# Deeper pipelining of the embedding gathers and weight splits, a re-planned turn schedule, and one pair-operand copy moved between engines

A Trainium2 kernel in raw Bass, reviewed for correctness before it was run.

## The reference

~~~python
import numpy as np
import jax
import jax.numpy as jnp
def _softmax(x, axis=-1):
    return jax.nn.softmax(x, axis=axis)
def _gelu(x):
    return jax.nn.gelu(x, approximate=True)
def _silu(x):
    return jax.nn.silu(x)
def _sigmoid(x):
    return jax.nn.sigmoid(x)
def _layernorm(x, axis=-1, eps=1e-05):
    m = jnp.mean(x, axis=axis, keepdims=True)
    v = jnp.var(x, axis=axis, keepdims=True)
    return (x - m) / jnp.sqrt(v + eps)
def _scatter_add(tgt, idx, src, axis=0):
    return tgt.at[idx].add(src)
def _segment_sum(src, seg, n):
    return jax.ops.segment_sum(src, seg, n)
kernel_name = 'mk_rec_standalone_d1_rec_r8_9939aa'
def setup_inputs(seed: int=0):
    np.random.seed(seed)
    _w = jnp.asarray
    def _rec_inputs():
        import jax
        import jax.numpy as jnp
        _rk = jax.random.key(seed)
        r_x_dense = -0.00338568 + 1.0005 * jax.random.normal(jax.random.fold_in(_rk, 1), (1024, 13), jnp.float32)
        r_x_sparse = jnp.stack([jax.random.randint(jax.random.fold_in(jax.random.fold_in(_rk, 2), 0), (1024,), 6, 49999, jnp.int32), jax.random.randint(jax.random.fold_in(jax.random.fold_in(_rk, 2), 1), (1024,), 4, 49989, jnp.int32), jax.random.randint(jax.random.fold_in(jax.random.fold_in(_rk, 2), 2), (1024,), 0, 49999, jnp.int32), jax.random.randint(jax.random.fold_in(jax.random.fold_in(_rk, 2), 3), (1024,), 0, 49991, jnp.int32), jax.random.randint(jax.random.fold_in(jax.random.fold_in(_rk, 2), 4), (1024,), 1, 49996, jnp.int32), jax.random.randint(jax.random.fold_in(jax.random.fold_in(_rk, 2), 5), (1024,), 1, 6250, jnp.int32), jax.random.randint(jax.random.fold_in(jax.random.fold_in(_rk, 2), 6), (1024,), 0, 49994, jnp.int32), jax.random.randint(jax.random.fold_in(jax.random.fold_in(_rk, 2), 7), (1024,), 6, 49999, jnp.int32), jax.random.randint(jax.random.fold_in(jax.random.fold_in(_rk, 2), 8), (1024,), 0, 6250, jnp.int32), jax.random.randint(jax.random.fold_in(jax.random.fold_in(_rk, 2), 9), (1024,), 5, 49999, jnp.int32), jax.random.randint(jax.random.fold_in(jax.random.fold_in(_rk, 2), 10), (1024,), 2, 49994, jnp.int32), jax.random.randint(jax.random.fold_in(jax.random.fold_in(_rk, 2), 11), (1024,), 5, 49997, jnp.int32), jax.random.randint(jax.random.fold_in(jax.random.fold_in(_rk, 2), 12), (1024,), 0, 49999, jnp.int32), jax.random.randint(jax.random.fold_in(jax.random.fold_in(_rk, 2), 13), (1024,), 1, 49998, jnp.int32), jax.random.randint(jax.random.fold_in(jax.random.fold_in(_rk, 2), 14), (1024,), 1, 49994, jnp.int32), jax.random.randint(jax.random.fold_in(jax.random.fold_in(_rk, 2), 15), (1024,), 2, 6250, jnp.int32), jax.random.randint(jax.random.fold_in(jax.random.fold_in(_rk, 2), 16), (1024,), 4, 49999, jnp.int32), jax.random.randint(jax.random.fold_in(jax.random.fold_in(_rk, 2), 17), (1024,), 0, 6250, jnp.int32), jax.random.randint(jax.random.fold_in(jax.random.fold_in(_rk, 2), 18), (1024,), 1, 49998, jnp.int32), jax.random.randint(jax.random.fold_in(jax.random.fold_in(_rk, 2), 19), (1024,), 1, 49998, jnp.int32), jax.random.randint(jax.random.fold_in(jax.random.fold_in(_rk, 2), 20), (1024,), 2, 49998, jnp.int32), jax.random.randint(jax.random.fold_in(jax.random.fold_in(_rk, 2), 21), (1024,), 2, 49995, jnp.int32), jax.random.randint(jax.random.fold_in(jax.random.fold_in(_rk, 2), 22), (1024,), 3, 49998, jnp.int32), jax.random.randint(jax.random.fold_in(jax.random.fold_in(_rk, 2), 23), (1024,), 2, 49997, jnp.int32), jax.random.randint(jax.random.fold_in(jax.random.fold_in(_rk, 2), 24), (1024,), 9, 6250, jnp.int32), jax.random.randint(jax.random.fold_in(jax.random.fold_in(_rk, 2), 25), (1024,), 2, 49993, jnp.int32)], axis=1)
        return (r_x_dense, r_x_sparse)
    r_x_dense, r_x_sparse = _rec_inputs()
    def _L0_rec_setup():
        import jax, jax.numpy as jnp
        import numpy as np
        N_DENSE = 13
        N_FIELDS = 26
        VOCAB = 6250
        K = 64
        BATCH = 2048
        HID = N_FIELDS * (N_FIELDS - 1) // 2 + N_FIELDS * K + N_DENSE
        key = jax.random.key(seed)
        ks = jax.random.split(key, 7)
        x_dense = jax.random.normal(ks[0], (BATCH, N_DENSE), dtype=jnp.float32)
        x_sparse = jax.random.randint(ks[1], (BATCH, N_FIELDS), 0, VOCAB)
        lim_e = np.sqrt(6.0 / (VOCAB + K))
        emb_tables = jax.random.uniform(ks[2], (N_FIELDS, VOCAB, K), minval=-lim_e, maxval=lim_e, dtype=jnp.float32)
        lim1 = np.sqrt(1.0 / HID)
        w1 = jax.random.uniform(ks[3], (HID, HID), minval=-lim1, maxval=lim1, dtype=jnp.float32)
        b1 = jax.random.uniform(ks[4], (HID,), minval=-lim1, maxval=lim1, dtype=jnp.float32)
        w2 = jax.random.uniform(ks[5], (HID, 1), minval=-lim1, maxval=lim1, dtype=jnp.float32)
        b2 = jax.random.uniform(ks[6], (1,), minval=-lim1, maxval=lim1, dtype=jnp.float32)
        return {'x_dense': x_dense, 'x_sparse': x_sparse, 'emb_tables': emb_tables, 'w1': w1, 'b1': b1, 'w2': w2, 'b2': b2}
    _L0_rec_all = _L0_rec_setup()
    _L0_rec_in = {k: v for k, v in _L0_rec_all.items() if k in ('emb_tables', 'w1', 'b1', 'w2', 'b2')}
    del _L0_rec_all
    return {'r_x_dense': r_x_dense, 'r_x_sparse': r_x_sparse, 'L0_rec_emb_tables': _L0_rec_in['emb_tables'], 'L0_rec_w1': _L0_rec_in['w1'], 'L0_rec_b1': _L0_rec_in['b1'], 'L0_rec_w2': _L0_rec_in['w2'], 'L0_rec_b2': _L0_rec_in['b2']}
def reference(r_x_dense, r_x_sparse, L0_rec_emb_tables, L0_rec_w1, L0_rec_b1, L0_rec_w2, L0_rec_b2):
    import jax
    import jax.numpy as jnp
    def _L0_rec_ref(x_dense, x_sparse, emb_tables, w1, b1, w2, b2):
        import jax, jax.numpy as jnp
        import numpy as np
        N_DENSE = 13
        N_FIELDS = 26
        VOCAB = 6250
        K = 64
        BATCH = 2048
        HID = N_FIELDS * (N_FIELDS - 1) // 2 + N_FIELDS * K + N_DENSE
        B = x_dense.shape[0]
        field_idx = jnp.arange(N_FIELDS)
        sparse_embed = emb_tables[field_idx[None, :], x_sparse]
        z = sparse_embed.reshape(B, N_FIELDS * K)
        gram = jnp.einsum('bik,bjk->bij', sparse_embed, sparse_embed)
        iu, ju = jnp.triu_indices(N_FIELDS, k=1)
        inner = gram[:, iu, ju]
        dnn_in = jnp.concatenate([x_dense, z, inner], axis=-1)
        h = jax.nn.relu(dnn_in @ w1 + b1)
        out = jax.nn.sigmoid(h @ w2 + b2)
        return out
    y = _L0_rec_ref(r_x_dense, r_x_sparse, L0_rec_emb_tables, L0_rec_w1, L0_rec_b1, L0_rec_w2, L0_rec_b2)
    return y
_drawn_inputs = setup_inputs
def setup_inputs(seed=0):
    import zlib
    import numpy as np
    out = dict(_drawn_inputs(seed))
    spreads = {}
    factors = {'r_x_dense': 5.385,
     'L0_rec_emb_tables': 8.0,
     'L0_rec_w1': 6.286,
     'L0_rec_b1': 8.0,
     'L0_rec_w2': 7.992}
    for name, (base, spread) in spreads.items():
        noise = np.random.default_rng([zlib.crc32(name.encode()), seed]).standard_normal(out[name].shape)
        drawn = base * np.exp(spread * noise) if base else spread * noise
        out[name] = jnp.asarray(drawn.astype(out[name].dtype))
    for name, factor in factors.items():
        out[name] = (out[name] * factor).astype(out[name].dtype)
    return out
~~~

## The kernel before

This version passed the check below.

~~~python
import concourse.bass as bass
from concourse import mybir
from contextlib import ExitStack
def product_interaction_mlp_kernel(nc, x_dense, x_sparse, emb, w1, b1, w2, b2, out):
    fp32 = mybir.dt.float32
    f32r = mybir.dt.float32r
    i32 = mybir.dt.int32
    ALU = mybir.AluOpType
    ACT = mybir.ActivationFunctionType
    AX = mybir.AxisListType
    P = 128
    BATCH, DENSE = x_dense.shape
    FIELDS, VOCAB, K = emb.shape
    HID = w1.shape[0]
    TILES = BATCH // P
    PAIRS = FIELDS * (FIELDS - 1) // 2
    FP = FIELDS // 2
    TAIL = PAIRS + DENSE + 1
    TT = -(-TAIL // P)
    KT = FP + TT
    LAST = TAIL - (TT - 1) * P
    HALVES = 2
    CW = [502, 500]
    HW = sum(CW)
    HSTEP = HID - HW
    BATCHES = [(0, 2), (2, 4), (6, 4), (10, FP - 10)]
    GB = 16
    GBANKS = P // GB
    RAW = 6
    SPL = 4
    LEAD = 2
    XS = 4
    RR = FIELDS // 2
    STEPS = [([0], [0, 1]), ([1], [0, 1])]
    for t in range(2, TILES, 2):
        STEPS += [([t, t + 1], [0]), ([t, t + 1], [1])]
    TURNS = KT * len(STEPS)
    PIECES = [(n, k, h) for n, (_, halves) in enumerate(STEPS) for k in range(KT) for h in halves]
    LOADS = [3 if k == KT - 1 else 1 for _, k, _ in PIECES]
    def place(t, ts, os, g0, gn, r, x):
        for q, u in enumerate(ts):
            AFTER.setdefault(u, []).append(("T", t, q))
        for q, u in enumerate(os):
            AFTER.setdefault(u, []).append(("O", t, q))
        for q in range(GBANKS):
            AFTER.setdefault(g0 + q // gn, []).append(("G", t, q))
        AFTER.setdefault(r, []).append(("R", t, 0))
        AFTER.setdefault(x, []).append(("X", t, 0))
    AFTER = {}
    place(0, [-1, 1, 5, 9], [0, 2, 6, 9], 12, 8, 12, 12)
    place(1, [13, 14, 17, 20], [15, 16, 18, 20], 21, 2, 25, 26)
    place(2, [28, 29, 30, 31], [28, 29, 30, 32], 33, 2, 37, 38)
    place(3, [31, 33, 37, 40], [38, 39, 40, 41], 42, 4, 43, 44)
    place(4, [48, 49, 51, 53], [49, 50, 52, 54], 55, 1, 63, 64)
    place(5, [57, 59, 61, 63], [64, 65, 66, 67], 68, 2, 72, 73)
    place(6, [74, 76, 77, 78], [75, 77, 79, 80], 81, 1, 89, 90)
    place(7, [91, 92, 93, 94], [92, 93, 95, 96], 97, 1, 105, 106)
    ORDER = [e for u in sorted(AFTER) for e in AFTER[u]]
    def count(kinds, event):
        return sum(e[0] in kinds for e in ORDER[:ORDER.index(event) + 1])
    USES = [(*e, j) for e in ORDER if e[0] in "TXR" for j in range(2 if e[0] == "R" else 1)]
    def bank(event, j=0):
        return USES.index((*event, j)) % 2
    emb_rows = emb.rearrange("f v k -> (f v) k")
    def row_of(i):
        return sum(FIELDS - 1 - m for m in range(i))
    with ExitStack() as ctx:
        def sb(name, shape, dt):
            return ctx.enter_context(nc.sbuf_tensor(name, shape, dt))
        def pb(name):
            return ctx.enter_context(nc.psum_tensor(name, [P, 512], fp32))
        def sem(name):
            return ctx.enter_context(nc.semaphore(name))
        idx = sb("idx", [P, TILES, FIELDS], i32)
        wrap = sb("wrap", [P, TILES, FIELDS], i32)
        base = sb("base", [P, TILES, FIELDS], i32)
        ident = sb("ident", [P, P], fp32)
        dense = sb("dense", [P, TILES, DENSE], fp32)
        w2b = sb("w2b", [P, HALVES, HW], fp32)
        b2b = sb("b2b", [TILES, 1], fp32)
        z = sb("z", [P, FIELDS * K], fp32)
        x_hi = sb("x_hi", [P, XS, KT, P], f32r)
        x_lo = sb("x_lo", [P, XS, KT, P], f32r)
        pair_u = sb("pair_u", [P, FIELDS, P], f32r)
        pair_v = sb("pair_v", [P, FIELDS, P], f32r)
        gram = sb("gram", [FIELDS, P, FIELDS], fp32)
        square = sb("square", [P, FIELDS, FIELDS], fp32)
        tail = sb("tail", [P, TT * P], fp32)
        w_raw = sb("w_raw", [P, RAW, HW], fp32)
        w_hi = sb("w_hi", [P, SPL, HW], f32r)
        w_lo = sb("w_lo", [P, SPL, HW], f32r)
        weighed = sb("weighed", [P, 2, 512], fp32)
        parts = sb("parts", [P, TILES * 2 * HALVES], fp32)
        logits = sb("logits", [P, TILES], fp32)
        y = sb("y", [TILES, P], fp32)
        acc = [pb(f"acc{j}") for j in range(4)]
        ps_x = [pb(f"ps_x{j}") for j in range(2)]
        ps_g = [pb(f"ps_g{j}") for j in range(2)]
        idx_in = sem("idx_in")
        dense_in = sem("dense_in")
        w2_in = sem("w2_in")
        b2_in = sem("b2_in")
        w_in = [sem(f"w_in{j}") for j in range(RAW)]
        base_done = sem("base_done")
        ident_zero = sem("ident_zero")
        ident_done = sem("ident_done")
        idx_step = sem("idx_step")
        idx_done = sem("idx_done")
        w2_zero = sem("w2_zero")
        gathered = [sem(f"gathered{q}") for q in range(len(BATCHES))]
        transposed = sem("transposed")
        x_hi_done = sem("x_hi_done")
        x_lo_done = sem("x_lo_done")
        pairs_act = sem("pairs_act")
        pairs_dve = sem("pairs_dve")
        gram_made = sem("gram_made")
        gram_act = sem("gram_act")
        gram_dve = sem("gram_dve")
        rows_made = sem("rows_made")
        rows_done = sem("rows_done")
        tail_done = sem("tail_done")
        w_hi_done = sem("w_hi_done")
        w_lo_done = sem("w_lo_done")
        w_used = sem("w_used")
        acc_made = sem("acc_made")
        acc_read = sem("acc_read")
        sum_done = sem("sum_done")
        y_made = sem("y_made")
        y_done = sem("y_done")
        out_done = sem("out_done")
        block = ctx.enter_context(nc.Block())
        def acc_of(n, t, h, c):
            tiles, halves = STEPS[n]
            return 2 * h + c if len(tiles) == 1 else 2 * c + tiles.index(t)
        LAST_OF = {1: [3], 2: [1, 3]}
        def gram_counts(n):
            return (n + 1) // 2, n // 2
        def raw_count(m):
            return 16 * sum(LOADS[i] for i in range(m % RAW, m + 1, RAW))
        @block.sync
        def _(sp):
            sp.dma_start(idx[:], x_sparse.rearrange("(t p) f -> p t f", p=P)).then_inc(idx_in, 16)
            def load_piece(m):
                _, k, h = PIECES[m]
                cols, slot = slice(h * HSTEP, h * HSTEP + HW), m % RAW
                if m >= RAW:
                    sp.wait_ge(w_lo_done, m - RAW + 1)
                if k < KT - 1:
                    r = DENSE + P * k
                    sp.dma_start(w_raw[:, slot, :], w1[r:r + P, cols]).then_inc(w_in[slot], 16)
                else:
                    n = PAIRS - (TT - 1) * P
                    sp.dma_start(w_raw[0:n, slot, :], w1[HID - n:HID, cols]).then_inc(w_in[slot], 16)
                    sp.dma_start(w_raw[n:n + DENSE, slot, :], w1[0:DENSE, cols]).then_inc(w_in[slot], 16)
                    sp.dma_start(w_raw[n + DENSE:LAST, slot, :],
                                 b1[cols].unsqueeze(0)).then_inc(w_in[slot], 16)
            for m in range(RAW):
                load_piece(m)
            sp.dma_start(dense[:], x_dense.rearrange("(t p) d -> p t d", p=P)).then_inc(dense_in, 16)
            sp.wait_ge(w2_zero, 1)
            for h in range(HALVES):
                o = 2 if h else 0
                sp.dma_start(w2b[:, h, o:HW],
                             w2[h * HSTEP + o:h * HSTEP + HW, :].rearrange("n o -> o n")
                             .broadcast_to([P, HW - o])).then_inc(w2_in, 16)
            sp.dma_start(b2b[:], b2.unsqueeze(0).broadcast_to([TILES, 1])).then_inc(b2_in, 16)
            for m in range(RAW, len(PIECES)):
                load_piece(m)
            sp.wait_ge(y_done, 1)
            sp.dma_start(out.rearrange("(t p) o -> t (p o)", p=P), y[:]).then_inc(out_done, 16)
            sp.wait_ge(out_done, 16)
        @block.gpsimd
        def _(pool):
            nc.gpsimd.iota(base[:], pattern=[[0, TILES], [VOCAB, FIELDS]], base=0,
                           channel_multiplier=0).then_inc(base_done, 1)
            nc.gpsimd.memset(ident[:], 0.0).then_inc(ident_zero, 1)
            pool.wait_ge(ident_zero, 1)
            nc.gpsimd.affine_select(out=ident[:], in_=ident[:], compare_op=ALU.not_equal, fill=1.0, base=0,
                                    pattern=[[-1, P]], channel_multiplier=1).then_inc(ident_done, 1)
            pool.wait_ge(idx_done, 1)
            for t in range(TILES):
                for q, (first, n) in enumerate(BATCHES):
                    if t >= 1:
                        pool.wait_ge(transposed, count("TX", ("T", t - 1, q)))
                    for f in range(2 * first, 2 * (first + n)):
                        pool.indirect_dma_start(
                            out=z[:, K * f:K * (f + 1)], out_offset=None, in_=emb_rows,
                            in_offset=bass.IndirectOffsetOnAxis(ap=idx[:, t, f:f + 1], axis=0),
                        ).then_inc(gathered[q], 16)
        @block.tensor
        def _(pe):
            def bank_free(event, j=0):
                u = USES.index((*event, j))
                if u >= 2:
                    kind, t, q, i = USES[u - 2]
                    if kind == "R":
                        pe.wait_ge(rows_done, 2 * count("R", (kind, t, q)) - 1 + i)
                    else:
                        pe.wait_ge(x_lo_done, count("TX", (kind, t, q)))
            def transpose_z(t, q):
                first, n = BATCHES[q]
                pe.wait_ge(gathered[q], 16 * 2 * n * (t + 1))
                bank_free(("T", t, q))
                for j in range(n):
                    last = nc.tensor.transpose(ps_x[bank(("T", t, q))][:, P * j:P * (j + 1)],
                                               z[:, P * (first + j):P * (first + j + 1)], ident[:])
                last.then_inc(transposed, 1)
            def pair_products(t, q):
                if q == 0:
                    pe.wait_ge(pairs_act, len(BATCHES) * (t + 1))
                    pe.wait_ge(pairs_dve, len(BATCHES) * (t + 1))
                n = GBANKS * t + q
                if n >= 2:
                    pe.wait_ge(*((gram_dve, gram_counts(n - 1)[1]) if n % 2 else
                                 (gram_act, gram_counts(n - 1)[0])))
                for g in range(GB):
                    s = GB * q + g
                    last = nc.tensor.matmul(ps_g[q % 2][0:FIELDS, g * FIELDS:(g + 1) * FIELDS],
                                            pair_u[:, :, s], pair_v[:, :, s], start=True, stop=True)
                last.then_inc(gram_made, 1)
            def product_rows(t):
                pe.wait_ge(gram_act, gram_counts(GBANKS * (t + 1))[0])
                pe.wait_ge(gram_dve, gram_counts(GBANKS * (t + 1))[1])
                for j in range(2):
                    bank_free(("R", t, 0), j)
                    for i in range(RR):
                        last = nc.tensor.transpose(
                            ps_x[bank(("R", t, 0), j)][:, FIELDS * i:FIELDS * (i + 1)],
                            gram[:, :, RR * j + i], ident[0:FIELDS, 0:FIELDS])
                    last.then_inc(rows_made, 1)
            def transpose_tail(t):
                pe.wait_ge(tail_done, t + 1)
                bank_free(("X", t, 0))
                for j in range(TT):
                    last = nc.tensor.transpose(ps_x[bank(("X", t, 0))][:, P * j:P * (j + 1)],
                                               tail[:, P * j:P * (j + 1)], ident[:])
                last.then_inc(transposed, 1)
            def multiply(m):
                n, k, h = PIECES[m]
                tiles, halves = STEPS[n]
                slot = m % SPL
                rows = LAST if k == KT - 1 else P
                for q, (first, _) in enumerate(BATCHES):
                    if k == first:
                        pe.wait_ge(x_lo_done, count("TX", ("T", tiles[-1], q)))
                if k == FP:
                    pe.wait_ge(x_lo_done, count("TX", ("X", tiles[-1], 0)))
                pe.wait_ge(w_hi_done, m + 1)
                pe.wait_ge(w_lo_done, m + 1)
                for c, w in enumerate(CW):
                    cols = slice(sum(CW[:c]), sum(CW[:c]) + w)
                    for t in tiles:
                        j = acc_of(n, t, h, c)
                        if k == 0 and n >= 1:
                            pe.wait_ge(acc_read, len(acc) * (n - 1) + j + 1)
                        o = acc[j][:, 0:w]
                        hi, lo = x_hi[0:rows, t % XS, k, :], x_lo[0:rows, t % XS, k, :]
                        nc.tensor.matmul(o, hi, w_hi[0:rows, slot, cols], start=k == 0, stop=False)
                        nc.tensor.matmul(o, hi, w_lo[0:rows, slot, cols], start=False, stop=False)
                        last = nc.tensor.matmul(o, lo, w_hi[0:rows, slot, cols], start=False,
                                                stop=k == KT - 1)
                        if k == KT - 1 and j not in LAST_OF[len(halves)]:
                            last.then_inc(acc_made, 1)
                last.then_inc(w_used, 1)
            PARTS = {"T": transpose_z, "G": pair_products, "R": lambda t, _: product_rows(t),
                     "X": lambda t, _: transpose_tail(t), "O": lambda t, q: None}
            pe.wait_ge(ident_done, 1)
            m = 0
            for u in range(-1, TURNS):
                if u >= 0:
                    for _ in STEPS[u // KT][1]:
                        multiply(m)
                        m += 1
                for kind, t, q in AFTER.get(u, []):
                    PARTS[kind](t, q)
            pe.wait_ge(sum_done, 1)
            nc.tensor.transpose(ps_x[0][0:TILES, 0:P], logits[:], ident[:]).then_inc(y_made, 1)
        @block.scalar
        def _(act):
            def split_piece(m):
                slot = m % SPL
                rows = LAST if PIECES[m][1] == KT - 1 else P
                act.wait_ge(w_in[m % RAW], raw_count(m))
                if m >= SPL:
                    act.wait_ge(w_used, m - SPL + 1)
                nc.scalar.copy(w_hi[0:rows, slot, :], w_raw[0:rows, m % RAW, :]).then_inc(w_hi_done, 1)
            def high_z(t, q):
                first, n = BATCHES[q]
                act.wait_ge(transposed, count("TX", ("T", t, q)))
                nc.scalar.copy(x_hi[:, t % XS, first:first + n, :].rearrange("p k b -> p (k b)"),
                               ps_x[bank(("T", t, q))][:, 0:n * P]).then_inc(x_hi_done, 1)
            def pair_operands(t, q):
                first, n = BATCHES[q]
                if q == 0 and t >= 1:
                    act.wait_ge(gram_made, GBANKS * t)
                act.wait_ge(x_hi_done, count("TX", ("T", t, q)))
                for par in range(2):
                    f = slice(2 * first + par, 2 * (first + n), 2)
                    high = x_hi[K * par:K * (par + 1), t % XS, first:first + n, :].bitcast(fp32)
                    nc.scalar.mul(pair_v[0:K, f, :], high, 0.5)
                    last = nc.scalar.copy(pair_u[0:K, f, :], high)
                last.then_inc(pairs_act, 1)
            def read_pairs(t, q):
                if q % 2 == 0:
                    act.wait_ge(gram_made, GBANKS * t + q + 1)
                    nc.scalar.copy(gram[:, GB * q:GB * (q + 1), :].rearrange("i b j -> i (b j)"),
                                   ps_g[q % 2][0:FIELDS, 0:GB * FIELDS]).then_inc(gram_act, 1)
            def read_rows(t):
                for j in range(2):
                    act.wait_ge(rows_made, 2 * t + j + 1)
                    nc.scalar.copy(square[:, RR * j:RR * (j + 1), :].rearrange("p i j -> p (i j)"),
                                   ps_x[bank(("R", t, 0), j)][:, 0:RR * FIELDS]).then_inc(rows_done, 1)
            def high_tail(t):
                act.wait_ge(transposed, count("TX", ("X", t, 0)))
                nc.scalar.copy(x_hi[:, t % XS, FP:KT, :].rearrange("p k b -> p (k b)"),
                               ps_x[bank(("X", t, 0))][:, 0:TT * P]).then_inc(x_hi_done, 1)
            PARTS = {"T": high_z, "O": pair_operands, "G": read_pairs, "R": lambda t, _: read_rows(t),
                     "X": lambda t, _: high_tail(t)}
            m = 0
            for u in range(-1, TURNS):
                ahead = LEAD if u < 0 else len(STEPS[u // KT][1])
                for _ in range(min(ahead, len(PIECES) - m)):
                    split_piece(m)
                    m += 1
                for kind, t, q in AFTER.get(u, []):
                    PARTS[kind](t, q)
            act.wait_ge(b2_in, 16)
            act.wait_ge(y_made, 1)
            nc.scalar.activation(y[:], ps_x[0][0:TILES, 0:P], ACT.Sigmoid, bias=b2b[:]).then_inc(y_done, 1)
        @block.vector
        def _(dve):
            dve.wait_ge(idx_in, 16)
            nc.vector.tensor_scalar(wrap[:], idx[:], 0, VOCAB, ALU.is_lt, ALU.mult).then_inc(idx_step, 1)
            dve.wait_ge(idx_step, 1)
            nc.vector.tensor_tensor(idx[:], idx[:], wrap[:], ALU.add).then_inc(idx_step, 1)
            dve.wait_ge(idx_step, 2)
            nc.vector.tensor_scalar(idx[:], idx[:], VOCAB - 1, 0, ALU.min, ALU.max).then_inc(idx_step, 1)
            dve.wait_ge(idx_step, 3)
            dve.wait_ge(base_done, 1)
            nc.vector.tensor_tensor(idx[:], idx[:], base[:], ALU.add).then_inc(idx_done, 1)
            nc.vector.memset(tail[:, TAIL:TT * P], 0.0)
            nc.vector.memset(tail[:, TAIL - 1:TAIL], 1.0)
            nc.vector.memset(w2b[:, 1, 0:2], 0.0).then_inc(w2_zero, 1)
            def split_piece(m):
                slot = m % SPL
                rows = LAST if PIECES[m][1] == KT - 1 else P
                dve.wait_ge(w_hi_done, m + 1)
                nc.vector.tensor_tensor(w_lo[0:rows, slot, :], w_raw[0:rows, m % RAW, :],
                                        w_hi[0:rows, slot, :], ALU.subtract).then_inc(w_lo_done, 1)
            def low_z(t, q):
                first, n = BATCHES[q]
                flat = "p k b -> p (k b)"
                dve.wait_ge(x_hi_done, count("TX", ("T", t, q)))
                nc.vector.tensor_tensor(x_lo[:, t % XS, first:first + n, :].rearrange(flat),
                                        ps_x[bank(("T", t, q))][:, 0:n * P],
                                        x_hi[:, t % XS, first:first + n, :].rearrange(flat),
                                        ALU.subtract).then_inc(x_lo_done, 1)
            def pair_operands(t, q):
                first, n = BATCHES[q]
                if q == 0 and t >= 1:
                    dve.wait_ge(gram_made, GBANKS * t)
                dve.wait_ge(x_lo_done, count("TX", ("T", t, q)))
                for par in range(2):
                    f = slice(2 * first + par, 2 * (first + n), 2)
                    part = slice(K * par, K * (par + 1))
                    nc.vector.tensor_copy(pair_u[K:2 * K, f, :], x_lo[part, t % XS, first:first + n, :])
                    last = nc.vector.tensor_copy(pair_v[K:2 * K, f, :], x_hi[part, t % XS, first:first + n, :])
                last.then_inc(pairs_dve, 1)
            def read_pairs(t, q):
                if q % 2 == 1:
                    dve.wait_ge(gram_made, GBANKS * t + q + 1)
                    nc.vector.tensor_copy(gram[:, GB * q:GB * (q + 1), :].rearrange("i b j -> i (b j)"),
                                          ps_g[q % 2][0:FIELDS, 0:GB * FIELDS]).then_inc(gram_dve, 1)
            def make_tail(t):
                if t == 0:
                    dve.wait_ge(dense_in, 16)
                dve.wait_ge(rows_done, 2 * t + 1)
                nc.vector.tensor_copy(tail[:, PAIRS:PAIRS + DENSE], dense[:, t, :])
                dve.wait_ge(rows_done, 2 * t + 2)
                for i in range(FIELDS - 1):
                    last = nc.vector.tensor_tensor(tail[:, row_of(i):row_of(i + 1)],
                                                   square[:, i, i + 1:FIELDS],
                                                   square[:, i + 1:FIELDS, i], ALU.add)
                last.then_inc(tail_done, 1)
            def low_tail(t):
                flat = "p k b -> p (k b)"
                dve.wait_ge(x_hi_done, count("TX", ("X", t, 0)))
                nc.vector.tensor_tensor(x_lo[:, t % XS, FP:KT, :].rearrange(flat),
                                        ps_x[bank(("X", t, 0))][:, 0:TT * P],
                                        x_hi[:, t % XS, FP:KT, :].rearrange(flat),
                                        ALU.subtract).then_inc(x_lo_done, 1)
            def second_layer(n):
                tiles, halves = STEPS[n]
                if n == 0:
                    dve.wait_ge(w2_in, 32)
                banks = sorted((acc_of(n, t, h, c), t, h, c)
                               for t in tiles for h in halves for c in range(len(CW)))
                for j, t, h, c in banks:
                    if j in LAST_OF[len(halves)]:
                        dve.wait_ge(w_used, PIECES.index((n, KT - 1, h)) + 1)
                    else:
                        before = sum(4 - len(LAST_OF[len(x)]) for _, x in STEPS[:n])
                        dve.wait_ge(acc_made, before + sum(b not in LAST_OF[len(halves)]
                                                           for b in range(j + 1)))
                    if len(acc) * n + j >= 2:
                        dve.wait_ge(acc_read, len(acc) * n + j - 1)
                    w, at = CW[c], sum(CW[:c])
                    nc.vector.scalar_tensor_tensor(
                        out=weighed[:, j % 2, 0:w], in0=acc[j][:, 0:w], scalar=0.0,
                        in1=w2b[:, h, at:at + w], op0=ALU.max, op1=ALU.mult,
                        accum_out=parts[:, 4 * t + 2 * h + c:4 * t + 2 * h + c + 1]).then_inc(acc_read, 1)
            PARTS = {"T": low_z, "O": pair_operands, "G": read_pairs, "R": lambda t, _: make_tail(t),
                     "X": lambda t, _: low_tail(t)}
            m = 0
            for u in range(-1, TURNS):
                ahead = LEAD if u < 0 else len(STEPS[u // KT][1])
                for _ in range(min(ahead, len(PIECES) - m)):
                    split_piece(m)
                    m += 1
                if u % KT == KT - 1 and u > 0:
                    second_layer(u // KT)
                for kind, t, q in AFTER.get(u, []):
                    PARTS[kind](t, q)
            dve.wait_ge(acc_read, len(acc) * len(STEPS))
            nc.vector.tensor_reduce(out=logits[:], in_=parts[:].rearrange("p (t c) -> p t c", c=4),
                                    axis=AX.X, op=ALU.add).then_inc(sum_done, 1)
_INS = ['r_x_dense', 'r_x_sparse', 'L0_rec_emb_tables', 'L0_rec_w1', 'L0_rec_b1', 'L0_rec_w2', 'L0_rec_b2']
_OUTS = [((1024, 1), 'float32')]
def kernel(**inputs):
    import numpy as _np
    import concourse.bacc as _bacc
    from concourse import mybir as _mybir
    from concourse.bass_utils import run_bass_kernel_spmd as _run
    nc = _bacc.Bacc("TRN2", target_bir_lowering=False, num_devices=1)
    arrays, args = {}, []
    for name in _INS:
        a = _np.ascontiguousarray(inputs[name])
        arrays[f"in_{name}_dram"] = a
        args.append(nc.dram_tensor(f"in_{name}_dram", a.shape, _mybir.dt.from_np(a.dtype), kind="ExternalInput").ap())
    for i, (shape, dtype) in enumerate(_OUTS):
        dt = _mybir.dt.from_np(_np.dtype(dtype))
        args.append(nc.dram_tensor(f"out_{i}_dram", shape, dt, kind="ExternalOutput").ap())
    product_interaction_mlp_kernel(nc, *args)
    r = _run(nc, [arrays], core_ids=[0])
    return r.results[0]["out_0_dram"]
~~~

## The change

The change lets the embedding gathers run a whole batch tile ahead by giving `z` two halves chosen by `t % 2`. It deepens the split-weight ring to six slots with a lead of four, and holds back early weight loads so that the first gathers get DMA bandwidth. A hand-written turn table replaces `place`, so that transposes, pair products and tails spread more evenly between the matmuls. The `x_hi` copy into the lower half of `pair_v` moves from the Vector engine to the Scalar engine to balance their load.

~~~diff
--- before.py
+++ after.py
@@ -26,36 +26,38 @@
     BATCHES = [(0, 2), (2, 4), (6, 4), (10, FP - 10)]
     GB = 16
     GBANKS = P // GB
     RAW = 6
-    SPL = 4
-    LEAD = 2
+    SPL = 6
+    LEAD = 4
     XS = 4
     RR = FIELDS // 2
     STEPS = [([0], [0, 1]), ([1], [0, 1])]
     for t in range(2, TILES, 2):
         STEPS += [([t, t + 1], [0]), ([t, t + 1], [1])]
     TURNS = KT * len(STEPS)
     PIECES = [(n, k, h) for n, (_, halves) in enumerate(STEPS) for k in range(KT) for h in halves]
     LOADS = [3 if k == KT - 1 else 1 for _, k, _ in PIECES]
-    def place(t, ts, os, g0, gn, r, x):
-        for q, u in enumerate(ts):
-            AFTER.setdefault(u, []).append(("T", t, q))
-        for q, u in enumerate(os):
-            AFTER.setdefault(u, []).append(("O", t, q))
-        for q in range(GBANKS):
-            AFTER.setdefault(g0 + q // gn, []).append(("G", t, q))
-        AFTER.setdefault(r, []).append(("R", t, 0))
-        AFTER.setdefault(x, []).append(("X", t, 0))
     AFTER = {}
-    place(0, [-1, 1, 5, 9], [0, 2, 6, 9], 12, 8, 12, 12)
-    place(1, [13, 14, 17, 20], [15, 16, 18, 20], 21, 2, 25, 26)
-    place(2, [28, 29, 30, 31], [28, 29, 30, 32], 33, 2, 37, 38)
-    place(3, [31, 33, 37, 40], [38, 39, 40, 41], 42, 4, 43, 44)
-    place(4, [48, 49, 51, 53], [49, 50, 52, 54], 55, 1, 63, 64)
-    place(5, [57, 59, 61, 63], [64, 65, 66, 67], 68, 2, 72, 73)
-    place(6, [74, 76, 77, 78], [75, 77, 79, 80], 81, 1, 89, 90)
-    place(7, [91, 92, 93, 94], [92, 93, 95, 96], 97, 1, 105, 106)
+    for turns, kind, t in [
+            ([-1, 1, 5, 8], "T", 0), ([0, 2, 6, 8], "O", 0), ([9, 9, 10, 10, 11, 11, 12, 12], "G", 0),
+            ([12], "R", 0), ([12], "T", 1), ([12], "X", 0),
+            ([13, 14, 15], "T1", 1), ([13, 14, 15, 16], "O", 1), ([17, 17, 18, 18, 19, 19, 20, 20], "G", 1),
+            ([21], "R", 1), ([22], "X", 1),
+            ([22, 23, 24, 26], "T", 2), ([23, 24, 25, 26], "O", 2), ([27, 27, 28, 28, 29, 29, 30, 30], "G", 2),
+            ([31], "R", 2), ([31], "T", 3), ([32], "X", 2),
+            ([32, 33, 35], "T1", 3), ([32, 33, 34, 35], "O", 3), ([37, 37, 38, 38, 39, 39, 40, 40], "G", 3),
+            ([41], "R", 3), ([42], "X", 3),
+            ([43, 45, 47, 49], "T", 4), ([44, 46, 48, 50], "O", 4), ([51, 51, 52, 52, 53, 53, 54, 54], "G", 4),
+            ([55], "R", 4), ([56], "X", 4),
+            ([56, 58, 60, 62], "T", 5), ([57, 59, 61, 63], "O", 5), ([64, 65, 66, 67, 68, 69, 70, 71], "G", 5),
+            ([72], "R", 5), ([73], "X", 5),
+            ([73, 75, 77, 79], "T", 6), ([74, 76, 78, 80], "O", 6), ([81, 81, 82, 82, 83, 83, 84, 84], "G", 6),
+            ([85], "R", 6), ([86], "X", 6),
+            ([86, 88, 90, 92], "T", 7), ([87, 89, 91, 93], "O", 7), ([95, 96, 97, 98, 99, 100, 101, 102], "G", 7),
+            ([103], "R", 7), ([104], "X", 7)]:
+        for q, u in enumerate(turns):
+            AFTER.setdefault(u, []).append((kind[0], t, q + len(kind) - 1))
     ORDER = [e for u in sorted(AFTER) for e in AFTER[u]]
     def count(kinds, event):
         return sum(e[0] in kinds for e in ORDER[:ORDER.index(event) + 1])
     USES = [(*e, j) for e in ORDER if e[0] in "TXR" for j in range(2 if e[0] == "R" else 1)]
@@ -77,9 +79,9 @@
         ident = sb("ident", [P, P], fp32)
         dense = sb("dense", [P, TILES, DENSE], fp32)
         w2b = sb("w2b", [P, HALVES, HW], fp32)
         b2b = sb("b2b", [TILES, 1], fp32)
-        z = sb("z", [P, FIELDS * K], fp32)
+        z = sb("z", [P, 2, FIELDS * K], fp32)
         x_hi = sb("x_hi", [P, XS, KT, P], f32r)
         x_lo = sb("x_lo", [P, XS, KT, P], f32r)
         pair_u = sb("pair_u", [P, FIELDS, P], f32r)
         pair_v = sb("pair_v", [P, FIELDS, P], f32r)
@@ -153,19 +155,21 @@
                     sp.dma_start(w_raw[0:n, slot, :], w1[HID - n:HID, cols]).then_inc(w_in[slot], 16)
                     sp.dma_start(w_raw[n:n + DENSE, slot, :], w1[0:DENSE, cols]).then_inc(w_in[slot], 16)
                     sp.dma_start(w_raw[n + DENSE:LAST, slot, :],
                                  b1[cols].unsqueeze(0)).then_inc(w_in[slot], 16)
-            for m in range(RAW):
+            for m in range(LEAD):
                 load_piece(m)
+                if m == 1:
+                    sp.wait_ge(gathered[0], 16 * 2 * BATCHES[0][1])
             sp.dma_start(dense[:], x_dense.rearrange("(t p) d -> p t d", p=P)).then_inc(dense_in, 16)
             sp.wait_ge(w2_zero, 1)
             for h in range(HALVES):
                 o = 2 if h else 0
                 sp.dma_start(w2b[:, h, o:HW],
                              w2[h * HSTEP + o:h * HSTEP + HW, :].rearrange("n o -> o n")
                              .broadcast_to([P, HW - o])).then_inc(w2_in, 16)
             sp.dma_start(b2b[:], b2.unsqueeze(0).broadcast_to([TILES, 1])).then_inc(b2_in, 16)
-            for m in range(RAW, len(PIECES)):
+            for m in range(LEAD, len(PIECES)):
                 load_piece(m)
             sp.wait_ge(y_done, 1)
             sp.dma_start(out.rearrange("(t p) o -> t (p o)", p=P), y[:]).then_inc(out_done, 16)
             sp.wait_ge(out_done, 16)
@@ -179,13 +183,13 @@
                                     pattern=[[-1, P]], channel_multiplier=1).then_inc(ident_done, 1)
             pool.wait_ge(idx_done, 1)
             for t in range(TILES):
                 for q, (first, n) in enumerate(BATCHES):
-                    if t >= 1:
-                        pool.wait_ge(transposed, count("TX", ("T", t - 1, q)))
+                    if t >= 2:
+                        pool.wait_ge(transposed, count("TX", ("T", t - 2, q)))
                     for f in range(2 * first, 2 * (first + n)):
                         pool.indirect_dma_start(
-                            out=z[:, K * f:K * (f + 1)], out_offset=None, in_=emb_rows,
+                            out=z[:, t % 2, K * f:K * (f + 1)], out_offset=None, in_=emb_rows,
                             in_offset=bass.IndirectOffsetOnAxis(ap=idx[:, t, f:f + 1], axis=0),
                         ).then_inc(gathered[q], 16)
         @block.tensor
         def _(pe):
@@ -202,9 +206,9 @@
                 pe.wait_ge(gathered[q], 16 * 2 * n * (t + 1))
                 bank_free(("T", t, q))
                 for j in range(n):
                     last = nc.tensor.transpose(ps_x[bank(("T", t, q))][:, P * j:P * (j + 1)],
-                                               z[:, P * (first + j):P * (first + j + 1)], ident[:])
+                                               z[:, t % 2, P * (first + j):P * (first + j + 1)], ident[:])
                 last.then_inc(transposed, 1)
             def pair_products(t, q):
                 if q == 0:
                     pe.wait_ge(pairs_act, len(BATCHES) * (t + 1))
@@ -297,8 +301,9 @@
                 for par in range(2):
                     f = slice(2 * first + par, 2 * (first + n), 2)
                     high = x_hi[K * par:K * (par + 1), t % XS, first:first + n, :].bitcast(fp32)
                     nc.scalar.mul(pair_v[0:K, f, :], high, 0.5)
+                    nc.scalar.copy(pair_v[K:2 * K, f, :], high)
                     last = nc.scalar.copy(pair_u[0:K, f, :], high)
                 last.then_inc(pairs_act, 1)
             def read_pairs(t, q):
                 if q % 2 == 0:
@@ -361,11 +366,10 @@
                     dve.wait_ge(gram_made, GBANKS * t)
                 dve.wait_ge(x_lo_done, count("TX", ("T", t, q)))
                 for par in range(2):
                     f = slice(2 * first + par, 2 * (first + n), 2)
-                    part = slice(K * par, K * (par + 1))
-                    nc.vector.tensor_copy(pair_u[K:2 * K, f, :], x_lo[part, t % XS, first:first + n, :])
-                    last = nc.vector.tensor_copy(pair_v[K:2 * K, f, :], x_hi[part, t % XS, first:first + n, :])
+                    last = nc.vector.tensor_copy(pair_u[K:2 * K, f, :],
+                                                 x_lo[K * par:K * (par + 1), t % XS, first:first + n, :])
                 last.then_inc(pairs_dve, 1)
             def read_pairs(t, q):
                 if q % 2 == 1:
                     dve.wait_ge(gram_made, GBANKS * t + q + 1)
~~~

## The check

The check is the build for the chip, then a run in the instruction-level simulator with its race detector on. The run must end, and the outputs must be finite and agree with the reference within bounds. The ways it can end:

A. it passes
B. a data race: two accesses to the same memory (SBUF, PSUM or DRAM) that nothing orders, a PSUM bank conflict among them
C. a semaphore race: a wait that different increments can meet, or an increment or clear that is not ordered with a wait and can change what the wait sees
D. deadlock or hang: instructions wait on each other for ever, whether the build finds the cycle, the simulator stops, or the run times out
E. NaN or inf turns up in an output or on the way
F. wrong values: finite, but they differ from the reference by more than the check allows
G. a read of memory that was never written or still holds another tile's data, or an access out of bounds
H. the build refuses the kernel: no space, an operand or instruction that the hardware rules do not allow, or a check of the builder such as low-precision accumulation
I. the chip stops the program with an error

## The review, before the run

**Gather semaphores (least trusted).** `z` is doubled, but the gathers still signal `gathered[q]`, one semaphore per field batch and not per half of `z`.
- Before, Pool waited for `("T", t - 1, q)` before gathering tile t. PE signals that only after `pe.wait_ge(gathered[q], 16 * 2 * n * (t + 1))` for tile t-1, so only one tile's increments were ever open on a semaphore.
- Now the guard is `if t >= 2` with `("T", t - 2, q)`. For q=0, tile 0 issues 4 DMAs (64 increments). Tile 1 issues 4 more on the same semaphore with no wait between.
- PE's wait for 64, and SP's new `sp.wait_ge(gathered[0], 16 * 2 * BATCHES[0][1])`, therefore face up to 128 unordered increments.
- The same holds later. Tile 2 starts after tile 0's transpose, while tile 1's wait for 128 can still be open. For q=1 the figures are 8 DMAs and 128 per tile.
- Issue order on Pool does not close this. The Trainium skill ("DMA: Bandwidth & Descriptors") says a DMA's increments come from up to 16 engines finishing independently. It adds that two in-flight DMAs sharing a semaphore can meet a wait early, and asks for one semaphore per in-flight slot.
- In practice 22 other gathers separate the two q=0 groups, so values would probably be right. The ordering is still unproven. Only a detector that treats the Pool queue as completing in order would accept it.

**z reuse.** Tile t overwrites the half of tile t-2 only after that batch's transposes signal. Safe.

**Schedule.** Every operand is placed before its multiply.
- Tile 0: T at -1, 1, 5, 8 for k=0, 2, 6, 10; X at 12 for turn 13.
- Tile 1: T at 12 to 15 for turn 16; X at 22 for turn 29.
- Tile 3: T at 31, 32, 33, 35 for turns 32, 34, 38, 42; X at 42 for turn 45.
- X5 at 73 for turn 77 and X7 at 104 for turn 109.
- `"T1"` gives q=1 to 3, because `len(kind) - 1` is 1.
- O follows its T and the previous tile's G; G follows O; R follows G; X follows R.

**PSUM.** `bank` and `bank_free` derive from the same `USES`. At turn 12 the uses are R0 (4, 5), T1q0 (6) and X0 (7), which wait for `rows_done` 1 and 2. The `ps_g` alternation is unchanged.

**tail, square, gram.** X(t-1) precedes R(t) and R(t) precedes G(t+1) throughout, so the next writers are ordered through PE.

**x slots.** T4 at 43 reuses tile 0's slot (last multiply at turn 15). T6 at 73 reuses tile 2's (last at 63). Safe.

**Weight ring.** In two-half steps ACT at turn u splits up to piece 2u+5 and needs `w_used` of 2u, which is PE through turn u-1. PE at turn u needs piece 2u+1, split by turn u-2. There is no cycle. Raw slots still wait for `w_lo_done`.

**SP start.** Its gather wait needs only the index load it already issued, DVE's index steps and Pool. Pieces 2 and 3 follow. No deadlock.

**pair_v.** ACT writes both halves after `gram_made`, and the increment is on its last copy. The values in `x_hi` are already rounded, so copying to f32r changes nothing. ACT already moved data across the 64-partition offset in the old kernel.

**Space.** The tensors sum to about 211,400 bytes per partition against about 212,992 usable. This is tight but fits.

**Numerics and initialisation.** Formulae, the `LAST` row limits and the tail padding are unchanged.

Chances: A 27%, B 4%, C 61%, D 2%, E 0.5%, F 1%, G 1%, H 3%, I 0.5%.

Forecast: C.

## The result

The version failed with a semaphore race.

~~~text
SemaphoreRace: Pool (I-485) increments semaphore 116:gathered0 from 64 to 80 and is not ordered after SP (I-56)'s wait for it >= 64, which can be met by Pool (I-407) (incremented it to 16), Pool (I-410) (incremented it to 32), Pool (I-413) (incremented it to 48), Pool (I-416) (incremented it to 64) and also by Pool (I-410) (incremented it to 32), Pool (I-413) (incremented it to 48), Pool (I-416) (incremented it to 64) and this update: on hardware the wait may pass after either.
~~~

## The repair

A later version passed the same check. Against the failing version:

~~~diff
--- before.py
+++ after.py
@@ -109,7 +109,7 @@
         idx_step = sem("idx_step")
         idx_done = sem("idx_done")
         w2_zero = sem("w2_zero")
-        gathered = [sem(f"gathered{q}") for q in range(len(BATCHES))]
+        gathered = [[sem(f"gathered{z}_{q}") for q in range(len(BATCHES))] for z in range(2)]
         transposed = sem("transposed")
         x_hi_done = sem("x_hi_done")
         x_lo_done = sem("x_lo_done")
@@ -135,6 +135,8 @@
             tiles, halves = STEPS[n]
             return 2 * h + c if len(tiles) == 1 else 2 * c + tiles.index(t)
         LAST_OF = {1: [3], 2: [1, 3]}
+        def splits(u):
+            return 2 if u < 0 else len(STEPS[u // KT][1]) + (LEAD - 2) * (u == 0)
         def gram_counts(n):
             return (n + 1) // 2, n // 2
         def raw_count(m):
@@ -157,9 +159,9 @@
                     sp.dma_start(w_raw[n + DENSE:LAST, slot, :],
                                  b1[cols].unsqueeze(0)).then_inc(w_in[slot], 16)
             for m in range(LEAD):
+                if m >= 2:
+                    sp.wait_ge(w_lo_done, m - 1)
                 load_piece(m)
-                if m == 1:
-                    sp.wait_ge(gathered[0], 16 * 2 * BATCHES[0][1])
             sp.dma_start(dense[:], x_dense.rearrange("(t p) d -> p t d", p=P)).then_inc(dense_in, 16)
             sp.wait_ge(w2_zero, 1)
             for h in range(HALVES):
@@ -190,7 +192,7 @@
                         pool.indirect_dma_start(
                             out=z[:, t % 2, K * f:K * (f + 1)], out_offset=None, in_=emb_rows,
                             in_offset=bass.IndirectOffsetOnAxis(ap=idx[:, t, f:f + 1], axis=0),
-                        ).then_inc(gathered[q], 16)
+                        ).then_inc(gathered[t % 2][q], 16)
         @block.tensor
         def _(pe):
             def bank_free(event, j=0):
@@ -203,7 +205,7 @@
                         pe.wait_ge(x_lo_done, count("TX", (kind, t, q)))
             def transpose_z(t, q):
                 first, n = BATCHES[q]
-                pe.wait_ge(gathered[q], 16 * 2 * n * (t + 1))
+                pe.wait_ge(gathered[t % 2][q], 16 * 2 * n * (t // 2 + 1))
                 bank_free(("T", t, q))
                 for j in range(n):
                     last = nc.tensor.transpose(ps_x[bank(("T", t, q))][:, P * j:P * (j + 1)],
@@ -323,8 +325,7 @@
                      "X": lambda t, _: high_tail(t)}
             m = 0
             for u in range(-1, TURNS):
-                ahead = LEAD if u < 0 else len(STEPS[u // KT][1])
-                for _ in range(min(ahead, len(PIECES) - m)):
+                for _ in range(min(splits(u), len(PIECES) - m)):
                     split_piece(m)
                     m += 1
                 for kind, t, q in AFTER.get(u, []):
@@ -417,8 +418,7 @@
                      "X": lambda t, _: low_tail(t)}
             m = 0
             for u in range(-1, TURNS):
-                ahead = LEAD if u < 0 else len(STEPS[u // KT][1])
-                for _ in range(min(ahead, len(PIECES) - m)):
+                for _ in range(min(splits(u), len(PIECES) - m)):
                     split_piece(m)
                     m += 1
                 if u % KT == KT - 1 and u > 0:
~~~

## Which parts matter

Each of these was run through the same check:

- only the part of the repair at lines 138 to 138 (from `def gram_counts(n):`) of the failing version: failed with a semaphore race, as before
- only the part of the repair at lines 160 to 162 (from `load_piece(m)`) of the failing version: failed with a semaphore race ("SemaphoreRace: Pool (I-486) increments semaphore 116:gathered0 from 64 to 80 and is not ordered after PE (I-1058)'s wait for it >= 64, which can be met by Pool (I-408) (incremented it to 16), Pool (I-411) (incremented it to 32), Pool (I-414) (incremented it to 48), Pool (I-417) (incremented it to 64) and also by Pool (I-411) (incremented it to 32), Pool (I-414) (incremented it to 48), Pool (I-417) (incremented it to 64) and this update: on hardware the wait may pass after either.")
- the repair without its part at lines 326 to 421 (from `ahead = LEAD if u < 0 else len(STEPS[u // KT][1])`) of the failing version: passed the check

## Why

**The lines at fault.** The change gives `z` two halves and relaxes Pool's guard to `if t >= 2`, waiting on `("T", t - 2, q)`. The semaphores stay one per field batch: `gathered = [sem(f"gathered{q}") for q in range(len(BATCHES))]`. Two tiles' gathers can now be in flight on one counter.

**Before the change.** Pool waited for `("T", t - 1, q)` before it gathered batch q of tile t. PE raises `transposed` for that event only after its own wait on `gathered[q]`. So every increment of tile t came after the wait for tile t-1.

**The arithmetic of the message.**
- Batch 0 has n = 2, so each tile issues 4 gathers on `gathered[0]`, or 64 counts.
- SP's new line `sp.wait_ge(gathered[0], 16 * 2 * BATCHES[0][1])` waits for 64.
- The message names I-407, I-410, I-413 and I-416 as the increments to 16, 32, 48 and 64. These are tile 0's four gathers.
- Instruction numbers step by 3 per gather, and a tile has 26 gathers. Tile 1's first gather is therefore 407 + 78 = 485, the I-485 that goes from 64 to 80.
- Tile 1 has no Pool wait, so nothing orders I-485 after the wait. The count of 64 can also be made of three gathers of tile 0 plus this one.

**SP's wait is not the root.** With only the part at lines 160 to 162 applied, that wait is gone. The check still fails with a semaphore race, now against PE (I-1058)'s wait for 64. PE's only wait for 64 on this semaphore is `transpose_z(0, 0)`. The same overlap exists for later tiles: tile 2 may start batch 0 after tile 0's transpose, while PE's wait for 128 is still open.

**What removes it.** Three edits form the cure.
- One semaphore per half and batch: `gathered = [[sem(f"gathered{z}_{q}") for q in range(len(BATCHES))] for z in range(2)]`.
- The increment goes to `gathered[t % 2][q]`.
- The wait becomes `pe.wait_ge(gathered[t % 2][q], 16 * 2 * n * (t // 2 + 1))`.

The next tile on the same counter is then t+2. Its gathers wait for a `transposed` count that PE reaches only after its wait for tile t. This restores the old ordering and does not merely silence the check.

The SP line also had to change, since `gathered[0]` is now a list. Its replacement, `sp.wait_ge(w_lo_done, m - 1)`, still holds back pieces 2 and 3. It counts a semaphore that only the Vector engine raises.

**What is unrelated.** The new helper `splits` changes nothing by itself: the run with only line 138 failed as before. Its use at lines 326 to 421 is not needed: the repair without it passed. That part only moves two early splits from turn -1 to turn 0.

**Not settled.** The three semaphore edits were not run without the SP edit. Not run either is an SP wait kept on `gathered[0][0]`. Tile 2's increments on that counter follow PE's wait for tile 0's 64, so it may be harmless; no run shows whether the checker would accept it. Simply dropping SP's wait beside the split counters was not run.

## On a chip

Yes, it could do harm: PE's wait could pass on counts from tile 1, and a transpose could then read part of `z` before a gather of tile 0 had landed. This rests on the Trainium skill, "DMA: Bandwidth & Descriptors", which reports stale reads when two DMAs in flight share a semaphore; with 22 other gathers between batch 0's two groups it may be rare, and no chip run is shown. An early pass of SP's wait alone would harm no data, since it only delays SP's later DMAs, none of which reads `z`.

## The review in hindsight

The review forecast C and named the cause. The deciding step was comparing the old and new Pool guards and seeing that the counter had not been split with the buffer: "the gathers still signal `gathered[q]`, one semaphore per field batch and not per half of `z`". It then counted "Tile 1 issues 4 more on the same semaphore with no wait between" and named both waits for 64. The tool reported SP's first, and PE's once SP's was removed.

It left 27% for a pass, on the chance of a detector "that treats the Pool queue as completing in order". The check does not treat it so. Its closures of the schedule, the weight ring and the space are not contradicted: the passing run keeps the new schedule, the six split slots and the doubled `z`.

## What to carry to other kernels

When a buffer gains a second slot and the producer's guard is relaxed by one trip, check that the completion semaphore was doubled too. For each wait, list every increment that may be issued before the wait is known to have passed; if they exceed the wait's count and can complete out of order, as DMAs can, a wrong set can meet it. Gathers issued in order from one queue still need a semaphore per slot in flight where a wait counts only one slot's increments while another slot's can be in flight too. A second engine that waits on the same counter, even only for pacing, is one more wait to order.
